# A change to a kernel

A Trainium2 kernel in Tile. Each change is traced through the code before it is run; then its result is given, and at the end why.

## The inputs

From the reference program:

~~~python
kernel_name = 'mk_decoder_preln_d1_seqx_r4_2af991'
~~~

The reference program's inputs, by name, type and shape:

~~~text
x: float32 [4, 512, 512]
ctx_2048: float32 [4, 64, 512]
L0_attn_Wq: float32 [2048, 512]
L0_attn_Wk: float32 [2048, 512]
L0_attn_Wv: float32 [2048, 512]
L0_attn_Wa: float32 [16, 512]
L0_attn_Wb: float32 [16, 512]
L0_attn_Wg: float32 [2048, 512]
L0_attn_Wo: float32 [512, 2048]
L0_attn_cw_q: float32 [2048, 4]
L0_attn_cb_q: float32 [2048]
L0_attn_cw_k: float32 [2048, 4]
L0_attn_cb_k: float32 [2048]
L0_attn_cw_v: float32 [2048, 4]
L0_attn_cb_v: float32 [2048]
L0_attn_A_log: float32 [16]
L0_attn_dt_bias: float32 [16]
L0_attn_norm_w: float32 [2048]
L0_xattn_Wq: float32 [512, 512]
L0_xattn_bq: float32 [512]
L0_xattn_Wkv: float32 [512, 1024]
L0_xattn_bkv: float32 [1024]
L0_xattn_Wp: float32 [512, 512]
L0_xattn_bp: float32 [512]
L0_ffn_ln1_w: float32 [512]
L0_ffn_ln2_w: float32 [512]
L0_ffn_wq: float32 [512, 2048]
L0_ffn_wk: float32 [512, 512]
L0_ffn_wv: float32 [512, 512]
L0_ffn_wo: float32 [2048, 512]
L0_ffn_qnorm_w: float32 [2048]
L0_ffn_knorm_w: float32 [512]
L0_ffn_router_w: float32 [512, 8]
L0_ffn_router_bias: float32 [8]
L0_ffn_wg: float32 [8, 512, 256]
L0_ffn_wu: float32 [8, 512, 256]
L0_ffn_wd: float32 [8, 256, 512]
~~~

## The kernel

This version passes the check below. Parts that the changes do not touch are left out, as marked.

~~~python
from contextlib import ExitStack
import numpy as np
import concourse.bass as bass
import concourse.tile as tile
from concourse import mybir
from concourse._compat import with_exitstack
F32 = mybir.dt.float32
AF = mybir.ActivationFunctionType
ALU = mybir.AluOpType
AX = mybir.AxisListType
PSUM = bass.MemoryType.PSUM
DRAM = bass.MemoryType.DRAM
P = 128
B, S, D = 4, 512, 512
NT = B * S // P
TB = S // P
KD = D // P
H1 = 16
HG = 2
NHG = H1 // HG
VD = H1 * P
M = 256
H2, HD2 = 16, 32
MAGIC = 1.5 * 2.0**23
H3, KV3, RD = 16, 4, 64
# ... lines 26 to 28 left out
C_ID, C_CAUSAL, C_ROPE, C_RANK, N_TAB = 0, 1, 2, 6, 7
def _tables():
    ta, t = np.zeros((P, N_TAB_A, P), np.float32), np.zeros((P, N_TAB, P), np.float32)
    r, c = np.arange(P)[:, None], np.arange(P)[None, :]
# ... lines 33 to 36 left out
    ta[:, C_INV : C_INV + 8] = np.eye(32, dtype=np.float32).reshape(1, 8, P)
    ta[:, C_ID4 : C_ID4 + 4] = (r == c)[:, None, :]
    t[:, C_CAUSAL] = np.where(c <= r, 0.0, MASKED)
    inv = (np.float32(1.0) / np.float32(1e6) ** (np.arange(0, RD, 2, dtype=np.float32) / np.float32(RD))).astype(np.float32)
    ang = (np.arange(S, dtype=np.float32)[:, None] * inv[None, :]).astype(np.float32)
    cos, sin = np.cos(ang), np.sin(ang)
    rope = np.concatenate([cos, cos, -sin, sin], axis=1).reshape(TB, P, P)
    t[:, C_ROPE : C_ROPE + TB] = rope.transpose(1, 0, 2)
    t[:, C_RANK, :NE] = np.arange(NE, 0, -1)
    return ta, t
def row(ap, shape):
    return ap.partition_broadcast(shape[0])
@with_exitstack
def decoder(ctx: ExitStack, tc: tile.TileContext, a: dict, out: bass.AP):
    nc = tc.nc
    x_t = a["x"].rearrange("(i p) d -> p i d", p=P)
    out_t = out.rearrange("(i p) d -> p i d", p=P)
    const = ctx.enter_context(tc.tile_pool(name="const", bufs=1))
    tab = const.tile([P, N_TAB, P], F32, name="tab")
    nc.sync.dma_start(tab, a["tables"])
    ident = tab[:, C_ID, :]
    mhalf = const.tile([P, 64], F32, name="mhalf")
    nc.vector.memset(mhalf, -0.5)
    def over(ap, n):
        return ap.unsqueeze(1).to_broadcast([P, n, ap.shape[1]])
    def along(ap, n):
        return ap.unsqueeze(2).to_broadcast([P, ap.shape[1], n])
    def rsqrt(dst, src, pool, add=0.0, mul=1.0):
        n = src.shape[1]
        t = pool.tile([P, 64], F32, name="rsq")
        nc.vector.tensor_scalar(t[:, :n], src, mul, add, ALU.mult, ALU.add)
        nc.gpsimd.tensor_tensor(dst, t[:, :n], mhalf[:, :n], ALU.pow)
    def layernorm(dst, src, pool):
        n = src.shape[1]
        mv = pool.tile([P, 4, 2], F32, name="ln_mv")
        for i in range(n):
            st = pool.tile([P, 6], F32, name="ln_st")
            nc.vector.bn_stats(st, src[:, i, :])
            nc.vector.bn_aggr(mv[:, i, :], st)
        rs = pool.tile([P, 4], F32, name="ln_rs")
# ... lines 77 to 82 stand in the diff
        keep = st.enter_context(tc.tile_pool(name="a_keep", bufs=1))
        wp = st.enter_context(tc.tile_pool(name="a_w", bufs=1))
        seq = st.enter_context(tc.tile_pool(name="a_seq", bufs=2))
        live = st.enter_context(tc.tile_pool(name="a_live", bufs=6))
        w2 = st.enter_context(tc.tile_pool(name="a_2", bufs=2))
        small = st.enter_context(tc.tile_pool(name="a_small", bufs=4))
        p_b = st.enter_context(tc.tile_pool(name="a_pb", bufs=4, space=PSUM))
        p_s = st.enter_context(tc.tile_pool(name="a_ps", bufs=2, space=PSUM))
        p_o = st.enter_context(tc.tile_pool(name="a_po", bufs=1, space=PSUM))
        tab_a = keep.tile([P, C_INV, P], F32, name="tab_a")
        nc.sync.dma_start(tab_a, a["a_tables"][:, 0:C_INV, :])
        up, ones1 = tab_a[:, C_UP, :], tab_a[:, C_ONE, 0:1]
        id4 = tab_a[:, C_ID4 : C_ID4 + 4, :].rearrange("p a b -> p (a b)")
        pp = keep.tile([P, 256], F32, name="pp")
        nc.sync.dma_start(pp, a["a_chan"])
        cw = pp[:, 0:192].rearrange("p (m h j) -> p m h j", m=3, h=H1)
        cb = pp[:, 192:240].rearrange("p (m h) -> p m h", m=3)
        nw = pp[:, 240:256]
        wab = keep.tile([P, KD, 32], F32, name="wab")
        nc.sync.dma_start(wab, a["a_wab"])
        dtb = keep.tile([P, H1], F32, name="dtb")
        nc.sync.dma_start(dtb, row(a["a_dt"], [P, H1]))
        alog = keep.tile([P, H1], F32, name="alog")
        nc.sync.dma_start(alog, row(a["a_alog"], [P, H1]))
        nc.scalar.activation(alog, alog, AF.Exp)
# ... lines 108 to 110 left out
        at_d = [dram.tile([HG * TB, CH], F32, name=f"at_d{n}") for n in range(SLOTS)]
        inv_d = [[dram.tile([HG * TB, CH], F32, name=f"{k}_d{n}") for k in "tx"] for n in range(2)]
        g_d = dram.tile([B, 2, H1 * TB, P], F32, name="g_d")
        r_d = [dram.tile([HG * TB, P], F32, name=f"r_d{n}") for n in range(SLOTS)]
        with tc.tile_pool(name="a_zero", bufs=1) as zp:
            zero = zp.tile([P, CH // P], F32, name="zero")
            nc.gpsimd.memset(zero, 0.0)
            for t in inv_d:
                for d in t:
                    nc.sync.dma_start(d.rearrange("c (p x) -> p c x", p=P), over(zero, HG * TB))
        elim = [keep.tile([2 * HG * TB * 4] + s, F32, name=n) for n, s in (("iA", [32, 32]), ("iT", [32, 32]), ("iW", [256]))]
        Yd = [keep.tile([P, TB, 64], F32, name=f"Y{n}") for n in range(2)]
# ... lines 123 to 131 left out
        def scale(dst, src, by, p):
            for c in range(TB):
                nc.scalar.activation(dst[:, c, :], src[:, c, :], AF.Identity, scale=by[:, p * TB + c : p * TB + c + 1])
        seqs = {}
        def prologue(b):
            x = []
            for c in range(TB):
                t = w2.tile([P, D], F32, name="x_in")
                nc.sync.dma_start(t, x_t[:, b * TB + c, :])
                x.append(t)
                if c % 2:
                    yield
                layernorm(t.unsqueeze(1), t.unsqueeze(1), small)
                if c == 0:
                    xnT = seq.tile([P, KD, S], F32, name="xnT")
                tp = p_b.tile([P, KD, P], F32, name="pb")
                for kd in range(KD):
                    nc.tensor.transpose(tp[:, kd, :], t[:, kd * P : (kd + 1) * P], ident)
                nc.scalar.copy(xnT[:, :, c * P : (c + 1) * P], tp)
                yield
            pab = p_b.tile([P, TB, 32], F32, name="pb")
            for c in range(TB):
                for kd in range(KD):
                    nc.tensor.matmul(pab[:, c, :], xnT[:, kd, c * P : (c + 1) * P], wab[:, kd, :], start=kd == 0, stop=kd == KD - 1)
            g_a, lg, beta, gam, ngam, gend, gall = (seq.tile([P, H1, TB], F32, name=n) for n in ("g_a", "lg", "beta", "gam", "ngam", "gend", "gall"))
            nc.scalar.activation(beta, pab[:, :, 16:32].rearrange("p i h -> p h i"), AF.Sigmoid)
            nc.vector.tensor_tensor(g_a, pab[:, :, 0:16].rearrange("p i h -> p h i"), along(dtb, TB), ALU.add)
# ... lines 159 to 178 left out
            pg = p_b.tile([P, 3, H1 * TB], F32, name="pb")
# ... lines 180 to 199 left out
            tp = p_b.tile([H1 * TB, 2, P], F32, name="pb")
# ... lines 201 to 217 left out
        def conv(b, hg, p, m, wt, dst):
            h = hg * HG + p
            xnT = seqs[b][0]
            pj = p_b.tile([P, S], F32, name="pb")
# ... lines 222 to 239 left out
        def stage1(m):
# ... lines 241 to 243 left out
            wk, wq = weights.pop((m, 1)), weights.pop((m, 0))
            def rows(n):
# ... lines 246 to 252 left out
            kT, kt = [], []
            ss = small.tile([P, HG * TB], F32, name="ss", bufs=2)
            for p in range(HG):
                t = live.tile([P, S], F32, name="kT")
# ... lines 257 to 261 left out
                tp = p_b.tile([P, TB, P], F32, name="pb")
# ... lines 263 to 286 left out
            for p in range(HG):
                scale(em[p], em[p], ee, p)
                pk = p_b.tile([P, TB, P], F32, name="pb")
# ... lines 290 to 292 left out
                at = w2.tile([P, TB, P], F32, name="at")
# ... lines 294 to 299 left out
            for p in range(HG):
# ... lines 301 to 309 left out
                pq = p_b.tile([P, TB, P], F32, name="pb")
# ... lines 311 to 318 left out
            pss = p_b.tile([P, HG * TB], F32, name="pb")
# ... lines 320 to 322 left out
            rq = small.tile([P, HG * TB], F32, name="rq", bufs=3)
# ... lines 324 to 369 left out
                x = w2.tile([P, TB, P], F32, name="X", bufs=4)
# ... lines 371 to 376 left out
        def stage2_values(m):
            b, hg = divmod(m, NHG)
            nr, rq = keys[m][4:]
            wv, wg = weights.pop((m, 2)), weights.pop((m, 3))
            tp = p_b.tile([HG * TB, P], F32, name="pb")
# ... lines 382 to 385 left out
            v_, gs = [], []
# ... lines 387 to 389 left out
                tp = p_b.tile([P, TB, P], F32, name="pb")
# ... lines 391 to 398 left out
                g = w2.tile([P, S], F32, name="gs", bufs=3)
# ... lines 400 to 408 left out
        def stage3(m):
            b, hg = divmod(m, NHG)
            xnT, beta, gam, ngam, gend, gall = seqs[b]
            kT, kd_, qg, pt, _, _ = keys.pop(m)
            Ts, Xs, ats = inverses.pop(m)
            v_, gs = pairs.pop(m)
            for p in range(HG):
                py = p_b.tile([P, TB, 64], F32, name="pb")
# ... lines 417 to 422 left out
                pt_ = p_b.tile([P, TB, 32], F32, name="pb")
                for c in range(TB):
                    nc.tensor.matmul(pt_[0:32, c, :], Xs[p][:, c, 32:64], Yd[p][:, c, 0:32], start=True, stop=True)
                px = p_b.tile([P, TB, 64], F32, name="pb")
# ... lines 427 to 434 left out
                py = p_b.tile([P, TB, 64], F32, name="pb")
# ... lines 436 to 442 left out
                px = p_b.tile([P, TB, 64], F32, name="pb")
# ... lines 444 to 454 left out
            po = [p_o.tile([P, TB, P], F32, name=f"po{p}") for p in range(HG)]
            for c in range(TB):
                cs = slice(c * P, (c + 1) * P)
                rs = []
                for p in range(HG):
# ... lines 460 to 463 left out
                    pk = p_s.tile([P, P], F32, name="ps")
                    nc.tensor.matmul(pk, kT[p][:, cs], st_[p], start=True, stop=True)
                    r = small.tile([P, P], F32, name="r", bufs=3)
                    nc.vector.scalar_tensor_tensor(r, pk, ngam[:, h, c : c + 1], v_[p][:, c, :], ALU.mult, ALU.add)
                    rs.append(r)
# ... lines 469 to 471 left out
                for p in range(HG):
                    pu = p_s.tile([P, P], F32, name="ps")
                    nc.tensor.matmul(pu, Xs[p][:, c, :], rs[p], start=True, stop=True)
                    u = small.tile([P, P], F32, name="u", bufs=4)
                    nc.scalar.copy(u, pu)
                    us.append(u)
                yield
                nst = list(st_)
                for p in range(HG):
                    h = hg * HG + p
                    if c < TB - 1:
                        pn = p_s.tile([P, P], F32, name="ps")
                        nc.tensor.matmul(pn, kd_[p][:, c, :], us[p], start=True, stop=True)
                        s_ = small.tile([P, P], F32, name="state", bufs=4)
                        if c == 0:
                            nc.scalar.copy(s_, pn)
# ... lines 488 to 490 left out
                for p in range(HG):
                    nc.tensor.matmul(po[p][:, c, :], us[p], pt[p][:, c, :], start=True, stop=c == 0)
                    if c > 0:
                        nc.tensor.matmul(po[p][:, c, :], st_[p], qg[p][:, cs], start=False, stop=True)
# ... lines 495 to 497 left out
            if hg == 0:
                acc[b] = w2.tile([P, S], F32, name="acc", bufs=1)
            for p in range(HG):
                o_ = w2.tile([P, S], F32, name="og", bufs=2)
                nc.vector.scalar_tensor_tensor(o_, chunks(po[p]), nw[:, hg * HG + p : hg * HG + p + 1], gs[p], ALU.mult, ALU.mult)
                og.append(o_)
            for p in range(HG):
                sq = w2.tile([P, S], F32, name="cv", bufs=5)
                nc.vector.tensor_tensor(sq, chunks(po[p]), rb[p], ALU.mult)
# ... lines 507 to 513 left out
        def output(m):
            b, hg = divmod(m, NHG)
            og = outs.pop(m)
            wot = wp.tile([P, HG, D], F32, name="wot", bufs=2)
            nc.sync.dma_start(wot, a["a_wo"][hg])
            for c in range(TB):
                pw = p_b.tile([P, D], F32, name="pb")
                for p in range(HG):
                    nc.tensor.matmul(pw, og[p][:, c * P : (c + 1) * P], wot[:, p, :], start=p == 0, stop=p == HG - 1)
                if hg == 0:
                    xa[c] = w2.tile([P, D], F32, name="xa", bufs=4)
                    nc.vector.tensor_copy(xa[c], pw)
                else:
                    nc.vector.tensor_tensor(xa[c], pw, xa[c], ALU.add)
                yield
            if hg == NHG - 1:
                pq = p_b.tile([P, TB], F32, name="pb")
                for c in range(TB):
                    nc.tensor.matmul(pq[:, c : c + 1], acc[b][:, c * P : (c + 1) * P], ones1, start=True, stop=True)
                rs = small.tile([P, TB], F32, name="a_rs")
                rsqrt(rs, pq, small, add=1e-6, mul=1.0 / VD)
                yield
                for c in range(TB):
                    xr = w2.tile([P, D], F32, name="x_in")
                    nc.sync.dma_start(xr, x_t[:, b * TB + c, :])
# ... lines 539 to 557 stand in the diff
        run(turns((stage2_inverse(0), 2), (stage1(1), 1)), stage2_values(0))
        for m in range(NP):
            rest = []
            if m:
                rest.append((output(m - 1), 1))
            if m + 2 < NP:
                if (m + 2) % NHG == 0:
                    assert (m + 2) // NHG in seqs
                rest.append((stage1(m + 2), 2))
            if m + 1 < NP:
                rest.append((stage2_values(m + 1), 1))
                rest.append((stage2_inverse(m + 1), 2))
            if (m + 4) % NHG == 0 and (m + 4) // NHG < B:
                rest.append((prologue((m + 4) // NHG), 1))
            rest = turns(*rest)
            for _ in stage3(m):
# ... lines 574 to 623 stand in the diff
            s = small.tile([P, H2], F32, name="fq_s")
            r = small.tile([P, H2], F32, name="fq_r")
            v = src.rearrange("p (n w) -> p n w", n=n)
            o = dst.rearrange("p (n w) -> p n w", n=n)
            nc.vector.tensor_reduce(s[:, :n], v, AX.X, ALU.max, apply_absolute_value=True)
            nc.vector.tensor_scalar(s[:, :n], s[:, :n], 1.0 / 127.0, 1e-8, ALU.mult, ALU.max)
            nc.vector.reciprocal(r[:, :n], s[:, :n])
            nc.vector.tensor_tensor(o, v, along(r[:, :n], width), ALU.mult)
            nc.vector.tensor_scalar(dst, dst, MAGIC, MAGIC, ALU.add, ALU.subtract)
            nc.vector.tensor_scalar(dst, dst, 127.0, -127.0, ALU.min, ALU.max)
            nc.gpsimd.tensor_tensor(o, o, along(s[:, :n], width), ALU.mult)
        ctxT = w1.tile([P, KD, M], F32, name="ctxT")
# ... lines 636 to 645 stand in the diff
            nc.vector.tensor_tensor(k, pk, bk, ALU.add)
# ... lines 647 to 655 stand in the diff
            nc.vector.tensor_scalar(v[:, :M], pv[:, :M], bv[:, c : c + 1], None, ALU.add)
            vq = w2.tile([P, D], F32, name="qq")
            quantised(vq[:, :M], v[:, :M], 1, M)
# ... lines 659 to 749 stand in the diff
            nc.scalar.activation(junk, src, AF.Square, accum_out=ss)
            r = small.tile([P, 1], F32, name="rms_r")
# ... lines 752 to 866 stand in the diff
        small = st.enter_context(tc.tile_pool(name="d_small", bufs=4))
        p_b = st.enter_context(tc.tile_pool(name="d_pb", bufs=2, space=PSUM))
        p_o = st.enter_context(tc.tile_pool(name="d_po", bufs=3, space=PSUM))
        ln2 = keep.tile([P, D], F32, name="ln2")
        nc.sync.dma_start(ln2, row(a["d_ln2"], [P, D]))
        rw = keep.tile([P, KD, NE], F32, name="rw")
        nc.sync.dma_start(rw, a["d_rw"].rearrange("(k p) e -> p k e", p=P))
        rb = keep.tile([P, NE], F32, name="rb")
        nc.sync.dma_start(rb, row(a["d_rb"], [P, NE]))
        def expert(e):
            wg = w2.tile([P, KD, NI], F32, name="wg")
            nc.sync.dma_start(wg, a["d_wg"][e].rearrange("(k p) c -> p k c", p=P))
            wu = w2.tile([P, KD, NI], F32, name="wu")
            nc.sync.dma_start(wu, a["d_wu"][e].rearrange("(k p) c -> p k c", p=P))
# ... lines 881 to 886 stand in the diff
        ss = keep.tile([P, NT], F32, name="ss")
        for i in range(NT):
            junk = w2.tile([P, D], F32, name="junk")
            nc.scalar.activation(junk, xs[:, i, :], AF.Square, accum_out=ss[:, i : i + 1])
        rr = keep.tile([P, NT], F32, name="rr")
        rsqrt(rr, ss, small, add=1e-6, mul=1.0 / D)
        for i in range(NT):
            h = w2.tile([P, D], F32, name="h")
            nc.vector.scalar_tensor_tensor(h, xs[:, i, :], rr[:, i : i + 1], ln2, ALU.mult, ALU.mult)
            tp = p_b.tile([P, KD, P], F32, name="pb")
            for kd in range(KD):
                nc.tensor.transpose(tp[:, kd, :], h[:, kd * P : (kd + 1) * P], ident)
            nc.scalar.copy(hT[:, :, i * P : (i + 1) * P], tp)
            for kd in range(KD):
                nc.tensor.matmul(plog[:, i, :], hT[:, kd, i * P : (i + 1) * P], rw[:, kd, :], start=kd == 0, stop=kd == KD - 1)
            x2 = w2.tile([P, D], F32, name="x2")
            nc.sync.dma_start(x2, x2d[i])
            nc.gpsimd.tensor_tensor(xs[:, i, :], xs[:, i, :], x2, ALU.add)
        sig = keep.tile([P, NT, NE], F32, name="sig")
        nc.scalar.activation(sig, plog, AF.Sigmoid)
        key = keep.tile([P, NT, NE], F32, name="key")
        nc.vector.tensor_tensor(key, sig, over(rb, NT), ALU.add)
        comb = keep.tile([P, NT, NE], F32, name="comb")
        hot = keep.tile([P, NT, NE], F32, name="hot")
        m = keep.tile([P, NT], F32, name="m")
        for n in range(2):
            nc.vector.tensor_reduce(m, key, AX.X, ALU.max)
            nc.vector.tensor_tensor(hot, key, along(m, NE), ALU.is_equal)
            nc.vector.tensor_tensor(hot, hot, over(tab[:, C_RANK, 0:NE], NT), ALU.mult)
            nc.vector.tensor_reduce(m, hot, AX.X, ALU.max)
            nc.vector.tensor_tensor(hot, hot, along(m, NE), ALU.is_equal)
# ... lines 918 to 923 left out
        nc.vector.tensor_reduce(m, comb, AX.X, ALU.add)
        nc.vector.reciprocal(m, m)
        nc.vector.tensor_tensor(comb, comb, along(m, NE), ALU.mult)
        for e in range(NE):
# ... lines 928 to 930 left out
            for b in range(B):
                act = w2.tile([P, NI // P, S], F32, name="act")
                for ic in range(NI // P):
                    pg, pu = (p_b.tile([P, S], F32, name=n) for n in ("pg", "pu"))
                    for w, pp_ in ((wg, pg), (wu, pu)):
                        for kd in range(KD):
                            nc.tensor.matmul(pp_, w[:, kd, ic * P : (ic + 1) * P], hT[:, kd, b * S : (b + 1) * S], start=kd == 0, stop=kd == KD - 1)
                    sg = w2.tile([P, S], F32, name="sg")
# ... lines 939 to 941 left out
                for c in range(TB):
                    i = b * TB + c
                    po = p_o.tile([P, D], F32, name="po", bufs=1)
                    for ic in range(NI // P):
                        nc.tensor.matmul(po, act[:, ic, c * P : (c + 1) * P], wd[:, ic, :], start=ic == 0, stop=ic == NI // P - 1)
                    nc.vector.scalar_tensor_tensor(xs[:, i, :], po, comb[:, i, e : e + 1], xs[:, i, :], ALU.mult, ALU.add)
                    if e == NE - 1:
                        nc.sync.dma_start(out_t[:, i, :], xs[:, i, :])
_OUT = (B, S, D)
def _layouts(i):
    def A(v):
        return np.ascontiguousarray(np.asarray(v))
    ta, t = _tables()
    d = {"tables": t, "a_tables": ta, "x": A(i["x"]).reshape(B * S, D)}
    w = np.stack([A(i[f"L0_attn_W{c}"]) for c in "qkvg"])
    d["a_w"] = A(w.reshape(4, NHG, HG * P, KD, P).transpose(1, 4, 0, 3, 2))
    d["a_wo"] = A(A(i["L0_attn_Wo"]).T.reshape(NHG, HG, P, D).transpose(0, 2, 1, 3))
    ab = np.concatenate([A(i["L0_attn_Wa"]), A(i["L0_attn_Wb"])])
    d["a_wab"] = A(ab.reshape(32, KD, P).transpose(2, 1, 0))
    cw = np.stack([A(i[f"L0_attn_cw_{c}"]) for c in "qkv"]).reshape(3, H1, P, 4)
# ... lines 962 to 971 left out
    d.update(b_bk=bkv[:D], b_bv=bkv[D:].reshape(KD, P).T)
    f = {n: i[f"L0_ffn_{n}"] for n in ("wq", "wk", "wv", "wo", "qnorm_w", "knorm_w", "ln1_w", "ln2_w", "router_w", "router_bias", "wg", "wu", "wd")}
    d.update(c_wq=f["wq"], c_wk=f["wk"], c_wv=f["wv"], c_wo=f["wo"], c_qn=f["qnorm_w"], c_kn=f["knorm_w"], c_ln1=f["ln1_w"])
# ... lines 975 to 993 left out
~~~

## The check

Each version is built for the chip and then run in the instruction-level simulator with its race detector on. The run must end, and the outputs must be finite and agree with the reference within bounds. A version can fail by a data race, a semaphore race, a deadlock, NaN or inf, wrong values, a read of memory that it has not written, or a refusal by the build. The simulator fills memory that was never written with NaN and refuses most reads of bytes that still belong to an earlier tile. Tile gives a tile its slot at its first write; tiles of one tag take their slots in the order in which the code first writes them, while other ready work may be reordered; a deadlock over slots is found when the kernel is built.

## Change 1, to the kernel above

~~~diff
--- before.py
+++ after.py
@@ -77,6 +77,19 @@
         rsqrt(rs[:, :n], mv[:, :n, 1], pool, add=1e-5)
         for i in range(n):
             nc.vector.tensor_scalar(dst[:, i, :], src[:, i, :], mv[:, i, 0:1], rs[:, i : i + 1], ALU.subtract, ALU.mult)
+    def run(*gs):
+        for g in gs:
+            for _ in g:
+                pass
+    def turns(*gs):
+        gs = [(g, n) for g, n in gs if g is not None]
+        while gs:
+            left = []
+            for g, n in gs:
+                if all(next(g, gs) is not gs for _ in range(n)):
+                    left.append((g, n))
+            gs = left
+            yield
     dram = ctx.enter_context(tc.tile_pool(name="dram", bufs=1, space=DRAM))
     x1d = dram.tile([NT, P, D], F32, name="x1d")
     with ExitStack() as st:
@@ -539,19 +552,6 @@
                     nc.vector.scalar_tensor_tensor(xr, xa[c], rs[:, c : c + 1], xr, ALU.mult, ALU.add)
                     nc.sync.dma_start(x1d[b * TB + c], xr)
                     yield
-        def run(*gs):
-            for g in gs:
-                for _ in g:
-                    pass
-        def turns(*gs):
-            gs = [(g, n) for g, n in gs if g is not None]
-            while gs:
-                left = []
-                for g, n in gs:
-                    if all(next(g, gs) is not gs for _ in range(n)):
-                        left.append((g, n))
-                gs = left
-                yield
         NP = B * NHG
         load_weights(0, 1, 0, 2, 3)
         run(prologue(0), stage1(0))
@@ -574,50 +574,39 @@
                 next(rest, None)
             run(rest)
         run(output(NP - 1))
-    stream = ctx.enter_context(tc.tile_pool(name="stream", bufs=1))
-    xs = stream.tile([P, NT, D], F32, name="xs")
-    for i in range(NT):
-        nc.sync.dma_start(xs[:, i, :], x1d[i])
-    cw_st = ctx.enter_context(ExitStack())
-    wc = cw_st.enter_context(tc.tile_pool(name="c_w", bufs=1))
-    c_wq = wc.tile([P, KD, H3 * P], F32, name="c_wq")
-    c_wk = wc.tile([P, KD, KV3 * P], F32, name="c_wk")
-    c_wv = wc.tile([P, KD, KV3 * P], F32, name="c_wv")
-    c_wo = wc.tile([P, H3, D], F32, name="c_wo")
     x2d = dram.tile([NT, P, D], F32, name="x2d")
+    x3d = dram.tile([NT, P, D], F32, name="x3d")
     with ExitStack() as st:
         keep = st.enter_context(tc.tile_pool(name="b_keep", bufs=1))
         small = st.enter_context(tc.tile_pool(name="b_small", bufs=4))
+        p_b = st.enter_context(tc.tile_pool(name="b_pb", bufs=3, space=PSUM))
+        p_s = st.enter_context(tc.tile_pool(name="b_ps", bufs=2, space=PSUM))
+        p_1 = st.enter_context(tc.tile_pool(name="b_p1", bufs=1, space=PSUM))
         prep = st.enter_context(ExitStack())
         w1 = prep.enter_context(tc.tile_pool(name="b_1", bufs=1))
         w2 = prep.enter_context(tc.tile_pool(name="b_prep", bufs=2))
-        p_s = st.enter_context(tc.tile_pool(name="b_ps", bufs=1, space=PSUM))
-        p_b = st.enter_context(tc.tile_pool(name="b_pb", bufs=2, space=PSUM))
-        p_o = st.enter_context(tc.tile_pool(name="b_po", bufs=1, space=PSUM))
-        p_a = st.enter_context(tc.tile_pool(name="b_pa", bufs=1, space=PSUM))
         wkv = w1.tile([P, KD, 2 * D], F32, name="wkv")
         ctx_s = w1.tile([P, 2, D], F32, name="ctx_s")
         nc.sync.dma_start(ctx_s, a["ctx"].rearrange("(k p) d -> p k d", p=P))
         nc.sync.dma_start(wkv, a["b_wkv"].rearrange("(k p) c -> p k c", p=P))
+        bk = w1.tile([P, D], F32, name="bk")
+        nc.sync.dma_start(bk, row(a["b_bk"], [P, D]))
+        bv = w1.tile([P, KD], F32, name="bv")
+        nc.sync.dma_start(bv, a["b_bv"])
         wq = keep.tile([P, KD, D], F32, name="wq")
         nc.sync.dma_start(wq, a["b_wq"].rearrange("(k p) c -> p k c", p=P))
         wpj = keep.tile([P, KD, D], F32, name="wpj")
         nc.sync.dma_start(wpj, a["b_wp"].rearrange("(k p) c -> p k c", p=P))
-        bq = keep.tile([P, D], F32, name="bq")
-        nc.sync.dma_start(bq, row(a["b_bq"], [P, D]))
-        bk = keep.tile([P, D], F32, name="bk")
-        nc.sync.dma_start(bk, row(a["b_bk"], [P, D]))
-        bp = keep.tile([P, D], F32, name="bp")
-        nc.sync.dma_start(bp, row(a["b_bp"], [P, D]))
-        bv = keep.tile([P, KD], F32, name="bv")
-        nc.sync.dma_start(bv, a["b_bv"])
-        for t, n in ((c_wq, "c_wq"), (c_wk, "c_wk"), (c_wv, "c_wv"), (c_wo, "c_wo")):
-            nc.sync.dma_start(t, a[n].rearrange("(k p) c -> p k c", p=P))
-        def transposed(src, pool, name):
+        rows = {}
+        for n, src, w in (("bq", "b_bq", D), ("bp", "b_bp", D), ("ln1", "c_ln1", D), ("qw", "c_qn", H3 * P), ("kw", "c_kn", KV3 * P)):
+            rows[n] = keep.tile([P, w], F32, name=n)
+            nc.sync.dma_start(rows[n], row(a[src], [P, w]))
+        bq, bp, ln1, qw, kw = rows.values()
+        def transposed(src, pool, name, bufs=2):
             tp = p_b.tile([P, KD, P], F32, name="pb")
             for kd in range(KD):
                 nc.tensor.transpose(tp[:, kd, :], src[:, kd * P : (kd + 1) * P], ident)
-            t = pool.tile([P, KD, P], F32, name=name)
+            t = pool.tile([P, KD, P], F32, name=name, bufs=bufs)
             nc.scalar.copy(t, tp)
             return t
         def quantised(dst, src, n, width):
@@ -636,10 +625,10 @@
         for kt in range(2):
             t = transposed(ctx_s[:, kt, :], w2, "xT")
             nc.vector.tensor_copy(ctxT[:, :, kt * P : (kt + 1) * P], t)
-        kT = keep.tile([P, KD, M], F32, name="kT")
-        val = keep.tile([P, 2, D], F32, name="val")
+        x_kT = keep.tile([P, KD, M], F32, name="x_kT")
+        x_val = keep.tile([P, 2, D], F32, name="x_val")
         for kt in range(2):
-            pk = p_o.tile([P, D], F32, name="po")
+            pk = p_b.tile([P, D], F32, name="pb")
             for kd in range(KD):
                 nc.tensor.matmul(pk, ctxT[:, kd, kt * P : (kt + 1) * P], wkv[:, kd, 0:D], start=kd == 0, stop=kd == KD - 1)
             k = w2.tile([P, D], F32, name="xn")
@@ -647,9 +636,9 @@
             kq = w2.tile([P, D], F32, name="qq")
             quantised(kq, k, H2, HD2)
             t = transposed(kq, w2, "xT")
-            nc.vector.tensor_copy(kT[:, :, kt * P : (kt + 1) * P], t)
+            nc.vector.tensor_copy(x_kT[:, :, kt * P : (kt + 1) * P], t)
         for c in range(KD):
-            pv = p_o.tile([P, D], F32, name="po")
+            pv = p_b.tile([P, D], F32, name="pb")
             for kd in range(KD):
                 nc.tensor.matmul(pv[:, :M], wkv[:, kd, D + c * P : D + (c + 1) * P], ctxT[:, kd, :], start=kd == 0, stop=kd == KD - 1)
             v = w2.tile([P, D], F32, name="xn")
@@ -659,91 +648,11 @@
             tp = p_b.tile([P, KD, P], F32, name="pb")
             for kt in range(2):
                 nc.tensor.transpose(tp[:, kt, :], vq[:, kt * P : (kt + 1) * P], ident)
-            nc.scalar.copy(val[:, :, c * P : (c + 1) * P], tp[:, 0:2, :])
+            nc.scalar.copy(x_val[:, :, c * P : (c + 1) * P], tp[:, 0:2, :])
         prep.close()
         w2 = st.enter_context(tc.tile_pool(name="b_2", bufs=2))
-        def queries(i):
-            xn = w2.tile([P, D], F32, name="xn")
-            layernorm(xn.unsqueeze(1), xs[:, i : i + 1, :], small)
-            xT = transposed(xn, w2, "xT")
-            pq = p_o.tile([P, D], F32, name="po")
-            for kd in range(KD):
-                nc.tensor.matmul(pq, xT[:, kd, :], wq[:, kd, :], start=kd == 0, stop=kd == KD - 1)
-            q = w2.tile([P, D], F32, name="q")
-            nc.vector.tensor_tensor(q, pq, bq, ALU.add)
-            nc.scalar.mul(q, q, float(1.0 / np.sqrt(np.float32(HD2))))
-            qq = w2.tile([P, D], F32, name="qq")
-            quantised(qq, q, H2, HD2)
-            return transposed(qq, w2, "qT")
-        def probabilities(qT, cc, ssum):
-            ps = p_s.tile([P, 4, 2, M], F32, name="ps")
-            for c in range(2):
-                for j in range(4):
-                    r = slice(j * HD2, (j + 1) * HD2)
-                    nc.tensor.matmul(ps[:, j, c, :], qT[r, 2 * cc + c, :], kT[r, 2 * cc + c, :], start=True, stop=True)
-            nm = small.tile([P, 8], F32, name="nm")
-            nc.vector.tensor_reduce(nm, ps.rearrange("p j c m -> p (j c) m"), AX.X, ALU.max, negate=True)
-            e = w2.tile([P, 8, M], F32, name="e")
-            for n in range(8):
-                h = (2 * cc + n % 2) * 4 + n // 2
-                nc.scalar.activation(e[:, n, :], ps[:, n // 2, n % 2, :], AF.Exp, bias=nm[:, n : n + 1], accum_out=ssum[:, h : h + 1])
-            ef = e.rearrange("p n m -> p (n m)")
-            nc.gpsimd.tensor_scalar(ef, ef, 255.0, MAGIC, ALU.mult, ALU.add)
-            return e
-        def weighted(e, cc, pa):
-            for m in range(4):
-                tp = p_b.tile([P, 4, P], F32, name="pb")
-                for n in range(2):
-                    for kt in range(2):
-                        nc.tensor.transpose(tp[:, 2 * n + kt, :], e[:, 2 * m + n, kt * P : (kt + 1) * P], ident)
-                eT = w2.tile([P, 4, P], F32, name="eT", bufs=3)
-                nc.vector.tensor_scalar(eT, tp, MAGIC, None, ALU.subtract)
-                for n in range(2):
-                    h = (2 * cc + n) * 4 + m
-                    for kt in range(2):
-                        nc.tensor.matmul(pa[:, h * HD2 : (h + 1) * HD2], eT[:, 2 * n + kt, :], val[:, kt, h * HD2 : (h + 1) * HD2], start=kt == 0, stop=kt == 1)
-        qT = queries(0)
-        ssum = small.tile([P, H2], F32, name="ssum")
-        e = probabilities(qT, 0, ssum)
-        for i in range(NT):
-            pa = p_a.tile([P, D], F32, name="pa")
-            e1 = probabilities(qT, 1, ssum)
-            if i + 1 < NT:
-                qT = queries(i + 1)
-            weighted(e, 0, pa)
-            if i + 1 < NT:
-                ssum_next = small.tile([P, H2], F32, name="ssum")
-                e = probabilities(qT, 0, ssum_next)
-            weighted(e1, 1, pa)
-            nc.vector.tensor_scalar(ssum, ssum, 255.0, None, ALU.mult)
-            nc.vector.reciprocal(ssum, ssum)
-            at = w2.tile([P, D], F32, name="q")
-            nc.vector.tensor_tensor(at.rearrange("p (h d) -> p h d", h=H2), pa.rearrange("p (h d) -> p h d", h=H2), along(ssum, HD2), ALU.mult)
-            aT = transposed(at, w2, "xT")
-            pw = p_o.tile([P, D], F32, name="po")
-            for kd in range(KD):
-                nc.tensor.matmul(pw, aT[:, kd, :], wpj[:, kd, :], start=kd == 0, stop=kd == KD - 1)
-            x2 = w2.tile([P, D], F32, name="x2")
-            nc.vector.tensor_tensor(x2, pw, bp, ALU.add)
-            nc.gpsimd.tensor_tensor(x2, x2, xs[:, i, :], ALU.add)
-            nc.sync.dma_start(x2d[i], x2)
-            layernorm(xs[:, i : i + 1, :], x2.unsqueeze(1), small)
-            if i + 1 < NT:
-                ssum = ssum_next
-    with ExitStack() as st:
-        keep = st.enter_context(tc.tile_pool(name="c_keep", bufs=1))
-        w2 = st.enter_context(tc.tile_pool(name="c_2", bufs=2))
-        small = st.enter_context(tc.tile_pool(name="c_small", bufs=4))
-        p_s = st.enter_context(tc.tile_pool(name="c_ps", bufs=2, space=PSUM))
-        p_b = st.enter_context(tc.tile_pool(name="c_pb", bufs=2, space=PSUM))
-        p_o = st.enter_context(tc.tile_pool(name="c_po", bufs=2, space=PSUM))
-        ln1 = keep.tile([P, D], F32, name="ln1")
-        nc.sync.dma_start(ln1, row(a["c_ln1"], [P, D]))
-        qw = keep.tile([P, H3 * P], F32, name="qw")
-        nc.sync.dma_start(qw, row(a["c_qn"], [P, H3 * P]))
-        kw = keep.tile([P, KV3 * P], F32, name="kw")
-        nc.sync.dma_start(kw, row(a["c_kn"], [P, KV3 * P]))
-        SC = float(1.0 / np.sqrt(P))
+        wc = st.enter_context(tc.tile_pool(name="c_w", bufs=3))
+        SC2 = 1.0 / P
         def rms(src, n):
             ss = small.tile([P, 1], F32, name="rms_s")
             junk = w2.tile([P, D], F32, name="junk", bufs=1)
@@ -752,115 +661,233 @@
             rsqrt(r, ss, small, add=1e-6, mul=1.0 / n)
             return r
         def rope(t, n, c):
-            v = t.rearrange("p (h d) -> p h d", h=n)
+            u = t.rearrange("p (h d) -> p h d", h=n)
             ang = tab[:, C_ROPE + c, :]
-            t1 = w2.tile([P, 8, RD], F32, name="rope_c", bufs=1)
-            t2 = w2.tile([P, 8, RD], F32, name="rope_s", bufs=1)
+            t1 = w2.tile([P, 4, RD], F32, name="rope_c")
+            t2 = w2.tile([P, 4, RD], F32, name="rope_s")
             hd = RD // 2
-            for h0 in range(0, n, 8):
-                m = min(8, n - h0)
-                u = v[:, h0 : h0 + m, :]
-                nc.gpsimd.tensor_tensor(t2[:, :m, 0:hd], u[:, :, hd:RD], over(ang[:, RD : RD + hd], m), ALU.mult)
-                nc.gpsimd.tensor_tensor(t2[:, :m, hd:RD], u[:, :, 0:hd], over(ang[:, RD + hd : 2 * RD], m), ALU.mult)
-                nc.vector.tensor_tensor(t1[:, :m, :], u[:, :, 0:RD], over(ang[:, 0:RD], m), ALU.mult)
-                nc.vector.tensor_tensor(u[:, :, 0:RD], t1[:, :m, :], t2[:, :m, :], ALU.add)
-        kv = {}
+            nc.gpsimd.tensor_tensor(t2[:, :n, 0:hd], u[:, :, hd:RD], over(ang[:, RD : RD + hd], n), ALU.mult)
+            nc.gpsimd.tensor_tensor(t2[:, :n, hd:RD], u[:, :, 0:hd], over(ang[:, RD + hd : 2 * RD], n), ALU.mult)
+            nc.vector.tensor_tensor(t1[:, :n, :], u[:, :, 0:RD], over(ang[:, 0:RD], n), ALU.mult)
+            nc.vector.tensor_tensor(u[:, :, 0:RD], t1[:, :n, :], t2[:, :n, :], ALU.add)
+        hTs = {}
+        def cross(i):
+            xi = w2.tile([P, D], F32, name="xi")
+            nc.sync.dma_start(xi, x1d[i])
+            yield
+            xn = w2.tile([P, D], F32, name="xn", bufs=1)
+            layernorm(xn.unsqueeze(1), xi.unsqueeze(1), small)
+            yield
+            xT = transposed(xn, w2, "xT")
+            yield
+            pq = p_b.tile([P, D], F32, name="pb")
+            for kd in range(KD):
+                nc.tensor.matmul(pq, xT[:, kd, :], wq[:, kd, :], start=kd == 0, stop=kd == KD - 1)
+            q = w2.tile([P, D], F32, name="xq", bufs=1)
+            nc.vector.tensor_tensor(q, pq, bq, ALU.add)
+            yield
+            nc.scalar.mul(q, q, float(1.0 / np.sqrt(np.float32(HD2))))
+            qq = w2.tile([P, D], F32, name="qq", bufs=1)
+            quantised(qq, q, H2, HD2)
+            yield
+            yield
+            qT = transposed(qq, w2, "x_qT")
+            yield
+            ssum = small.tile([P, H2], F32, name="ssum", bufs=2)
+            pa = p_1.tile([P, D], F32, name="pa")
+            def weighted(e, hs):
+                tp = p_b.tile([P, 4, P], F32, name="pb")
+                for n in range(2):
+                    for kt in range(2):
+                        nc.tensor.transpose(tp[:, 2 * n + kt, :], e[:, n, kt * P : (kt + 1) * P], ident)
+                eT = w2.tile([P, 4, P], F32, name="x_eT")
+                nc.vector.tensor_scalar(eT, tp, MAGIC, None, ALU.subtract)
+                yield
+                for n, h in enumerate(hs):
+                    for kt in range(2):
+                        nc.tensor.matmul(pa[:, h * HD2 : (h + 1) * HD2], eT[:, 2 * n + kt, :], x_val[:, kt, h * HD2 : (h + 1) * HD2], start=kt == 0, stop=kt == 1)
+            before = None
+            for n in range(0, H2, 2):
+                hs = (n, n + 1)
+                ps = p_1.tile([P, 2, M], F32, name="x_ps")
+                for m, h in enumerate(hs):
+                    r = slice(h % 4 * HD2, (h % 4 + 1) * HD2)
+                    nc.tensor.matmul(ps[:, m, :], qT[r, h // 4, :], x_kT[r, h // 4, :], start=True, stop=True)
+                nm = small.tile([P, 2], F32, name="nm")
+                nc.vector.tensor_reduce(nm, ps, AX.X, ALU.max, negate=True)
+                e = w2.tile([P, 2, M], F32, name="x_e", bufs=3)
+                for m, h in enumerate(hs):
+                    nc.scalar.activation(e[:, m, :], ps[:, m, :], AF.Exp, bias=nm[:, m : m + 1], accum_out=ssum[:, h : h + 1])
+                ef = e.rearrange("p n m -> p (n m)")
+                nc.gpsimd.tensor_scalar(ef, ef, 255.0, MAGIC, ALU.mult, ALU.add)
+                yield
+                if before:
+                    yield from weighted(*before)
+                before = (e, hs)
+            nc.vector.tensor_scalar(ssum, ssum, 255.0, None, ALU.mult)
+            nc.vector.reciprocal(ssum, ssum)
+            yield
+            yield from weighted(*before)
+            at = w2.tile([P, D], F32, name="xn", bufs=1)
+            nc.vector.tensor_tensor(at.rearrange("p (h d) -> p h d", h=H2), pa.rearrange("p (h d) -> p h d", h=H2), along(ssum, HD2), ALU.mult)
+            yield
+            aT = transposed(at, w2, "xT")
+            yield
+            pw = p_b.tile([P, D], F32, name="pb")
+            for kd in range(KD):
+                nc.tensor.matmul(pw, aT[:, kd, :], wpj[:, kd, :], start=kd == 0, stop=kd == KD - 1)
+            x2 = w2.tile([P, D], F32, name="x2")
+            nc.vector.tensor_tensor(x2, pw, bp, ALU.add)
+            nc.gpsimd.tensor_tensor(x2, x2, xi, ALU.add)
+            nc.sync.dma_start(x2d[i], x2)
+            yield
+            x3 = w2.tile([P, D], F32, name="x3")
+            layernorm(x3.unsqueeze(1), x2.unsqueeze(1), small)
+            nc.sync.dma_start(x3d[i], x3)
+            yield
+            r = rms(x3, D)
+            h = w2.tile([P, D], F32, name="xn", bufs=1)
+            nc.vector.scalar_tensor_tensor(h, x3, r, ln1, ALU.mult, ALU.mult)
+            yield
+            hTs[i] = transposed(h, w2, "hT", bufs=3)
+            yield
+        kv, qs = {}, {}
+        chunk_q = [(a["c_wk"], 0), (a["c_wv"], 0)] + [(a["c_wq"], g * D) for g in range(4)]
+        ahead_q, ahead_o = [], []
+        def load_q(n):
+            w, c0 = chunk_q[n % len(chunk_q)]
+            t = wc.tile([P, KD, D], F32, name="c_q")
+            nc.sync.dma_start(t, w[:, c0 : c0 + D].rearrange("(k p) c -> p k c", p=P))
+            ahead_q.append(t)
+        def load_o(n):
+            t = wc.tile([P, 4, D], F32, name="c_o", bufs=2)
+            nc.sync.dma_start(t, a["c_wo"][n % 4 * D : (n % 4 + 1) * D].rearrange("(k p) c -> p k c", p=P))
+            ahead_o.append(t)
         def qkv(i):
             c = i % TB
+            hT = hTs.pop(i)
+            def project(n):
+                w = ahead_q.pop(0)
+                pj = p_b.tile([P, D], F32, name="pb")
+                for kd in range(KD):
+                    nc.tensor.matmul(pj, hT[:, kd, :], w[:, kd, :], start=kd == 0, stop=kd == KD - 1)
+                if 6 * i + n + 3 < 6 * NT:
+                    load_q(6 * i + n + 3)
+                return pj
+            def channels(t, dst):
+                tp = p_b.tile([P, 4, P], F32, name="pb")
+                for n in range(4):
+                    nc.tensor.transpose(tp[:, n, :], t[:, n * P : (n + 1) * P], ident)
+                nc.scalar.copy(dst, tp)
             kT, val = (w2.tile([P, KV3, P], F32, name=n, bufs=TB + 1) for n in ("kT", "val"))
             kv[i] = (kT, val)
-            r = rms(xs[:, i, :], D)
-            h = w2.tile([P, D], F32, name="h", bufs=1)
-            nc.vector.scalar_tensor_tensor(h, xs[:, i, :], r, ln1, ALU.mult, ALU.mult)
-            tp = p_b.tile([P, KD, P], F32, name="pb")
-            for kd in range(KD):
-                nc.tensor.transpose(tp[:, kd, :], h[:, kd * P : (kd + 1) * P], ident)
-            hT = w2.tile([P, KD, P], F32, name="hT", bufs=1)
-            nc.scalar.copy(hT, tp)
-            def project(w, c0):
-                pj = p_o.tile([P, D], F32, name="po")
-                for kd in range(KD):
-                    nc.tensor.matmul(pj, hT[:, kd, :], w[:, kd, c0 : c0 + D], start=kd == 0, stop=kd == KD - 1)
-                return pj
-            pk = project(c_wk, 0)
+            pk = project(0)
             rk = rms(pk, KV3 * P)
             kk = w2.tile([P, KV3 * P], F32, name="kk", bufs=1)
             nc.vector.scalar_tensor_tensor(kk, pk, rk, kw, ALU.mult, ALU.mult)
+            yield
             rope(kk, KV3, c)
-            pv = project(c_wv, 0)
+            pv = project(1)
             nc.scalar.copy(val.rearrange("p g d -> p (g d)"), pv)
-            q = w2.tile([P, H3 * P], F32, name="q", bufs=1)
+            yield
+            channels(kk, kT)
             sq = small.tile([P, 4], F32, name="sq")
+            before = None
+            qT = []
             for g in range(4):
-                pq = project(c_wq, g * D)
+                pq = project(2 + g)
                 junk = w2.tile([P, D], F32, name="junk", bufs=1)
                 nc.scalar.activation(junk, pq, AF.Square, accum_out=sq[:, g : g + 1])
-                nc.vector.tensor_copy(q[:, g * D : (g + 1) * D], pq)
+                q = w2.tile([P, D], F32, name="q")
+                nc.vector.tensor_tensor(q, pq, qw[:, g * D : (g + 1) * D], ALU.mult)
+                rope(q, 4, c)
+                yield
+                if before is not None:
+                    qT.append(w2.tile([P, 4, P], F32, name="qT", bufs=7))
+                    channels(before, qT[-1])
+                    yield
+                before = q
             rq = small.tile([P, 1], F32, name="rq")
             nc.vector.tensor_reduce(rq, sq, AX.X, ALU.add)
-            rsqrt(rq, rq, small, add=1e-6, mul=1.0 / (H3 * P))
-            nc.vector.scalar_tensor_tensor(q, q, rq, qw, ALU.mult, ALU.mult)
-            rope(q, H3, c)
-            tp = p_b.tile([P, KV3, P], F32, name="pb")
-            for g in range(KV3):
-                nc.tensor.transpose(tp[:, g, :], kk[:, g * P : (g + 1) * P], ident)
-            nc.scalar.copy(kT, tp)
-            qT = w2.tile([P, H3, P], F32, name="qT")
-            for g in range(4):
-                tp = p_b.tile([P, 4, P], F32, name="pb")
-                for n in range(4):
-                    nc.tensor.transpose(tp[:, n, :], q[:, (4 * g + n) * P : (4 * g + n + 1) * P], ident)
-                nc.scalar.copy(qT[:, 4 * g : 4 * g + 4, :], tp)
-            return qT
-        qT = qkv(0)
-        for i in range(NT):
+            rsqrt(rq, rq, small, add=1e-6 / SC2, mul=1.0 / (H3 * P) / SC2)
+            yield
+            qT.append(w2.tile([P, 4, P], F32, name="qT", bufs=7))
+            channels(before, qT[-1])
+            qs[i] = (qT, rq)
+        def attention(i):
             c = i % TB
             tiles = [kv[k] for k in range(i - c, i + 1)]
             nk = (c + 1) * P
-            nextq = None
+            qT, rq = qs.pop(i)
             oT = w2.tile([P, H3, P], F32, name="oT", bufs=1)
-            def scores(hp):
-                ps = p_s.tile([P, 2, S], F32, name="ps")
-                for n in range(2):
-                    for k, (kT, _) in enumerate(tiles):
-                        nc.tensor.matmul(ps[:, n, k * P : (k + 1) * P], qT[:, 2 * hp + n, :], kT[:, hp // 2, :], start=True, stop=True)
-                diag = ps[:, :, nk - P : nk]
-                nc.vector.tensor_tensor(diag, diag, over(tab[:, C_CAUSAL, :], 2), ALU.add)
-                nm = small.tile([P, 2], F32, name="nm")
-                nc.vector.tensor_reduce(nm, ps[:, :, :nk], AX.X, ALU.max, negate=True)
-                nc.vector.tensor_scalar(nm, nm, SC, None, ALU.mult)
-                e = w2.tile([P, 2, S], F32, name="e")
-                es = small.tile([P, 2], F32, name="es")
-                for n in range(2):
-                    nc.scalar.activation(e[:, n, :nk], ps[:, n, :nk], AF.Exp, bias=nm[:, n : n + 1], scale=SC, accum_out=es[:, n : n + 1])
+            both = 2 if c < 2 else 1
+            def scores(g, out):
+                e = w2.tile([P, 4, S], F32, name="e")
+                es = small.tile([P, 4], F32, name="es")
+                nm = small.tile([P, 4], F32, name="nm")
+                for n in range(0, 4, both):
+                    ps = p_s.tile([P, both, S // both], F32, name="ps")
+                    for m in range(both):
+                        for k, (kT, _) in enumerate(tiles):
+                            nc.tensor.matmul(ps[:, m, k * P : (k + 1) * P], qT[g][:, n + m, :], kT[:, g, :], start=True, stop=True)
+                    diag = ps[:, :, nk - P : nk]
+                    nc.vector.tensor_tensor(diag, diag, over(tab[:, C_CAUSAL, :], both), ALU.add)
+                    nc.vector.tensor_reduce(nm[:, n : n + both], ps[:, :, :nk], AX.X, ALU.max, negate=True)
+                    nc.vector.tensor_scalar(nm[:, n : n + both], nm[:, n : n + both], rq, None, ALU.mult)
+                    for m in range(both):
+                        nc.scalar.activation(e[:, n + m, :nk], ps[:, m, :nk], AF.Exp, bias=nm[:, n + m : n + m + 1], scale=rq, accum_out=es[:, n + m : n + m + 1])
+                    yield
                 nc.vector.reciprocal(es, es)
-                for n in range(2):
+                for n in range(4):
                     nc.vector.tensor_scalar(e[:, n, :nk], e[:, n, :nk], es[:, n : n + 1], None, ALU.mult)
-                return e
-            e = scores(0)
-            for hp in range(H3 // 2):
-                e_next = scores(hp + 1) if hp + 1 < H3 // 2 else None
-                po = p_o.tile([P, 2, P], F32, name="po")
-                for k0 in range(0, c + 1, 2):
-                    m = min(2, c + 1 - k0)
-                    tp = p_b.tile([P, 2, 2, P], F32, name="pb")
-                    for k in range(m):
-                        for n in range(2):
-                            nc.tensor.transpose(tp[:, k, n, :], e[:, n, (k0 + k) * P : (k0 + k + 1) * P], ident)
-                    eT = w2.tile([P, 2, 2, P], F32, name="eT")
-                    nc.scalar.copy(eT[:, :m], tp[:, :m])
-                    for k in range(m):
-                        nc.tensor.matmul(po, tiles[k0 + k][1][:, hp // 2, :], eT[:, k], start=k0 + k == 0, stop=k0 + k == c)
-                nc.vector.tensor_copy(oT[:, 2 * hp : 2 * hp + 2, :], po)
-                e = e_next
-                if hp == 4 and i + 1 < NT:
-                    nextq = qkv(i + 1)
-            pw = p_o.tile([P, D], F32, name="po")
-            for h in range(H3):
-                nc.tensor.matmul(pw, oT[:, h, :], c_wo[:, h, :], start=h == 0, stop=h == H3 - 1)
-            nc.vector.tensor_tensor(xs[:, i, :], pw, xs[:, i, :], ALU.add)
-            qT = nextq
-    cw_st.close()
+                out.append(e)
+                yield
+            def values(g, e):
+                po = p_1.tile([P, 4, P], F32, name="po")
+                for k, (_, val) in enumerate(tiles):
+                    tp = p_b.tile([P, 4, P], F32, name="pb")
+                    for n in range(4):
+                        nc.tensor.transpose(tp[:, n, :], e[:, n, k * P : (k + 1) * P], ident)
+                    eT = w2.tile([P, 4, P], F32, name="eT")
+                    nc.scalar.copy(eT, tp)
+                    yield
+                    nc.tensor.matmul(po, val[:, g, :], eT, start=k == 0, stop=k == c)
+                nc.vector.tensor_copy(oT[:, 4 * g : 4 * g + 4, :], po)
+                yield
+            es = []
+            yield from scores(0, es)
+            for g in range(4):
+                if g < 3:
+                    yield from scores(g + 1, es)
+                yield from values(g, es.pop(0))
+            x3 = w2.tile([P, D], F32, name="x3_in")
+            nc.sync.dma_start(x3, x3d[i])
+            pw = p_1.tile([P, D], F32, name="po")
+            for n in range(4):
+                w = ahead_o.pop(0)
+                for m in range(4):
+                    nc.tensor.matmul(pw, oT[:, 4 * n + m, :], w[:, m, :], start=n + m == 0, stop=n + m == 6)
+                if 4 * i + n + 2 < 4 * NT:
+                    load_o(4 * i + n + 2)
+                yield
+            nc.vector.tensor_tensor(x3, pw, x3, ALU.add)
+            nc.sync.dma_start(x3d[i], x3)
+        for n in range(3):
+            load_q(n)
+        for n in range(2):
+            load_o(n)
+        run(turns((cross(0), 1), (cross(1), 1)))
+        run(qkv(0))
+        for i in range(NT):
+            rest = []
+            if i + 1 < NT:
+                rest.append((qkv(i + 1), 1))
+            if i + 2 < NT:
+                rest.append((cross(i + 2), 2))
+            rest = turns(*rest)
+            for _ in attention(i):
+                next(rest, None)
+            run(rest)
     with ExitStack() as st:
         keep = st.enter_context(tc.tile_pool(name="d_keep", bufs=1))
         w2 = st.enter_context(tc.tile_pool(name="d_2", bufs=2))
@@ -881,6 +908,9 @@
             wd = w2.tile([P, NI // P, D], F32, name="wd")
             nc.sync.dma_start(wd, a["d_wd"][e].rearrange("(k p) c -> p k c", p=P))
             return wg, wu, wd
+        xs = keep.tile([P, NT, D], F32, name="xs")
+        for i in range(NT):
+            nc.sync.dma_start(xs[:, i, :], x3d[i])
         weights = expert(0)
         hT = keep.tile([P, KD, NT * P], F32, name="hT")
         plog = p_o.tile([P, NT, NE], F32, name="plog", bufs=1)
~~~

### Trace

1. The hunks, in order.
 - `run` and `turns` move up to the body of `decoder`, same text.
 - The resident `xs` stream and the resident `c_w` weights go. `x3d` (DRAM) is added, and the PSUM pools become `b_pb` 3, `b_ps` 2 and `b_p1` 1.
 - `bk`, `bv` move to `b_1`; `ln1`, `qw`, `kw` come in through `rows`; `transposed` gets `bufs=2`.
 - `x_kT`, `x_val` are renamed, and the prep projections use tag `pb`.
 - `queries`/`probabilities`/`weighted` become the generator `cross(i)`, with tags `xi`, `xn`, `x_ps`, `x_e`, `x_eT`, `pa`.
 - `qkv` and `attention` become generators. Weights stream through `c_q` (3) and `c_o` (2), and `rq` is folded into the Exp scale.
 - The driver is `run(turns((cross(0), 1), (cross(1), 1)))`, then the loop over `i`.
 - The last phase loads `xs` from `x3d`.

2. Moved helpers. `run(...)` and `turns(...)` are called only after their new definitions, and neither closes over a local of the first block. Stage A is unchanged by the move.

3. PSUM space. `pb` is [P, 512] fp32, one 2 KiB bank, times 3. `ps` is `[P, both, S // both]`, 512 fp32 in either form, times 2. In `p_1`, `pa`, `x_ps` (2 x 256 fp32) and `po` take one bank each. 3 + 2 + 3 = 8 banks, and the Trainium skill's PSUM page gives eight. It fits exactly.

4. SBUF space, main part of the block, in KiB per partition.
 - `b_keep`: `wq` 8, `wpj` 8, `bq` 2, `bp` 2, `ln1` 2, `qw` 8, `kw` 2, `x_kT` 4, `x_val` 4 = 40.
 - `c_w`: 3 x 8 + 2 x 8 = 40.
 - `b_2`: `xi` 4, `xn` 2, `xT` 4, `xq` 2, `qq` 2, `x_qT` 4, `x_eT` 4, `x_e` 6, `x2` 4, `x3` 4, `hT` 6, `junk` 2, rope 4, `kT` 10, `val` 10, `kk` 2, `q` 4, `qT` 14, `oT` 8, `e` 16, `eT` 4, `x3_in` 4 = 120.
 - `const`: 3584 + 256 bytes.
 - `b_small`, padded to 32 bytes a tile: `rsq` 1024, `fq_s`/`fq_r` 512, `ln_mv`/`ln_st`/`ln_rs` 384, `rms_s`/`rms_r` 256, `ssum`/`nm`/`sq`/`rq`/`es` 640 = 2816.
 In bytes: 200 x 1024 = 204800, + 3840 + 2816 = 211456. The Trainium skill's SBUF page gives about 208 KiB usable, which is 212992. It fits by about 1.5 KiB, provided no left-out line adds another tile.

5. Does the scale survive the folding? `rq = rsqrt((sum/(H3*P) + 1e-6) * P)`, that is 1/sqrt(P) times the reciprocal rms. `qw` is multiplied in before `rope`, and a per-row scalar commutes with the rotation. `nm` is minus the row maximum times `rq`, and Exp takes `scale=rq`. The softmax is the former one.

6. Streamed weights. `load_q(0..2)`, then `project(n)` uses chunk 6i+n and loads 6i+n+3. At i=0, n=0, chunk 3 takes the slot of chunk 0, whose last matmul is already written above it. At i=15, n=3, the test 96 < 96 stops it. `c_o`: chunk 4i+n+2 follows the use of 4i+n; the stop is at 64. `stop=n + m == 6` holds only for n=3, m=3, and `start` only for 0, 0, so the group of 16 is right.

7. Single-buffer `xn` under the paired start. `cross(0)` writes xn#1, `cross(1)` wants xn#2 one turn later, and the transposes that read xn#1 are written after that. Does anything needed to release xn#1 wait on xn#2? The transposes need only xn#1 and the first `pb` tile, which precedes the `pb` tile of `cross(1)`. Work that is ready may be reordered, so this closes.

8. Single-buffer `pa` under the paired start. The lines:
 `pa = p_1.tile([P, D], F32, name="pa")` with `p_1` at `bufs=1`;
 first write: `nc.tensor.matmul(pa[:, h * HD2 : ...], eT[...], x_val[...])` in `weighted`;
 last read: the `tensor_tensor` into `at`, after all eight pairs of heads.
 Call the two tiles pa(0) and pa(1). The first matmul of `cross(0)` precedes that of `cross(1)`, so pa(0) gets the bank. pa(1) can have its first write only once `at` of `cross(0)` has been computed, which needs `weighted` for all eight pairs of `cross(0)`. What does `cross(1)` hold meanwhile?

9. The turns by hand from the first scores.
 - Turn a: c0 scores 1; c1 scores 1.
 - Turn b: c0 scores 2; c1 scores 2.
 (The `yield` follows the Exp block; `before` is None in the first trip, so the second scores come next.)
 - The generator then enters `weighted` for pair 1. Turn c: c0 transposes and writes eT(0,1); c1 does so for eT(1,1).
 - Turn d: c0 matmuls pair 1 into pa(0), scores 3; c1 has its pair-1 matmuls into pa(1), scores 3.
 - Turn e: eT(0,2), then eT(1,2).
 - Turn f: pair-2 matmuls of each, scores 4.
 - Turn g: eT(0,3), then eT(1,3).
 The order of `x_eT` first writes is (0,1), (1,1), (0,2), (1,2), (0,3), ...

10. Slots of `x_eT`. `eT = w2.tile([P, 4, P], F32, name="x_eT")` in a pool of `bufs=2` has two slots.
 - eT(0,1) takes slot 0 and eT(1,1) slot 1.
 - The matmuls of eT(0,1) go into pa(0), which is live, so slot 0 comes free and eT(0,2) takes it.
 - eT(0,2) is read into pa(0) and slot 0 is free again; eT(1,2) is next of its tag and takes it.
 - Both slots now hold tiles of `cross(1)`. Their only readers are matmuls into pa(1).
 - eT(0,3) needs a slot, so it waits for eT(1,1) or eT(1,2) to be read, hence for pa(1), hence for the release of pa(0), hence for pair 3 of `cross(0)`, which reads eT(0,3).

11. Can reordering break the cycle? eT(0,3) cannot overtake eT(1,2), because tiles of one tag are first written in code order. Even if it could, eT(1,1) would still hold one slot for pa(1). Could the matmuls of `cross(1)` go early? They need the `pa` bank, which has one buffer. Could pa(0) be released early? `at` reads all of `pa.rearrange(...)`, so all sixteen heads are required. No timing enters, so the cycle closes on every schedule.

12. Is lockstep real? `turns` with weights 1 and 1 steps each generator once per turn, and both bodies have the same yields. Neither can finish before the other has reached `weighted`. In the later loop only one `cross` is open at a time, since `run(rest)` drains it, so the fault is confined to the paired start.

13. Remaining places. `hT` has 3 buffers with at most two or three live. Each `x3d[i]` is written by `cross(i)`, read into `x3_in`, rewritten, and then read into `xs`, all under the same names. `x_kT` and `x_val` are filled before `prep.close()`. `x_ps` and `x_e` of either generator are released by reductions, Exps and transposes that need no `pa`. Nothing else fails earlier.

14. Weighing. The narrow SBUF sum fits, the arithmetic agrees, and the weight streams close. The `pa`/`x_eT` cycle in the very first `cross` pair is certain and lies in slot allocation, so the build should find it before any instruction is simulated. The forecast is a deadlock over slots.

Verdict before the run: it deadlocks (chance of passing: 4 in 100).

### Result

The version deadlocked.

~~~text
DeadlockException: Deadlock detected!
Tile c_q_18189 (needed by I-18190, InstDMACopy from kernel.py::760) is waiting for a slot of tag 'c_q' (without tag= or offset=, a tile's tag is its name) of pool 'c_w' (bufs=3); all of that tag's slots are held by c_q_17666, c_q_17668, c_q_17670.
Tile c_o_18859 (needed by I-18860, InstDMACopy from kernel.py::764) is waiting for a slot of tag 'c_o' (without tag= or offset=, a tile's tag is its name) of pool 'c_w' (bufs=2); all of that tag's slots are held by c_o_17672, c_o_17674.
Tile xi_18352 (needed by I-18353, InstDMACopy from kernel.py::676) is waiting for a slot of tag 'xi' (without tag= or offset=, a tile's tag is its name) of pool 'b_2' (bufs=2); all of that tag's slots are held by xi_17676, xi_17678.
Tile pa_17776 (needed by I-17831, InstMatmult from kernel.py::708) is waiting for a slot of tag 'pa' (without tag= or offset=, a tile's tag is its name) of pool 'b_p1' (bufs=1); all of that tag's slots are held by pa_17765.
Tile x_eT_17889 (needed by I-17890, InstTensorScalarPtr from kernel.py::704) is waiting for a slot of tag 'x_eT' (without tag= or offset=, a tile's tag is its name) of pool 'b_2' (bufs=2); all of that tag's slots are held by x_eT_17816, x_eT_17856.
Tile pb_17931 (needed by I-17932, InstMatmult from kernel.py::702) is waiting for a slot of tag 'pb' (without tag= or offset=, a tile's tag is its name) of pool 'b_pb' (bufs=3); all of that tag's slots are held by pb_17884, pb_17891, pb_17924.
Tile x_ps_17955 (needed by I-17956, InstMatmult from kernel.py::715) is waiting for a slot of tag 'x_ps' (without tag= or offset=, a tile's tag is its name) of pool 'b_p1' (bufs=1); all of that tag's slots are held by x_ps_17942.
Tile x_e_17947 (needed by I-17948, InstActivation from kernel.py::720) is waiting for a slot of tag 'x_e' (without tag= or offset=, a tile's tag is its name) of pool 'b_2' (bufs=3); all of that tag's slots are held by x_e_17880, x_e_17907, x_e_17920.
[cut]
~~~

## Trying a fix

Steps 8 to 10 found this: pa_17776 waits for pa_17765, and x_eT_17889 waits while x_eT_17816 and x_eT_17856 hold both slots. All eight banks are taken, so the paired start must go: cross(0) first, then cross(1).

~~~diff
--- before.py
+++ after.py
@@ -877,5 +877,5 @@
         for n in range(2):
             load_o(n)
-        run(turns((cross(0), 1), (cross(1), 1)))
+        run(cross(0), cross(1))
         run(qkv(0))
         for i in range(NT):
~~~

All matmuls of cross(0) into `pa`, and the read into `at`, now precede the first `x_eT` of cross(1) in code, so no slot wait points forward. Space totals do not change. The loop already keeps one cross open. The remaining risk is a hidden fault: neighbouring heads write one `x_ps` bank from different 32-row groups, SBUF fits by about 1.5 KiB, and the later interleaving has not yet been built. A pass is likelier than not. Chance of passing: 80 in 100.

The patched version failed with a data race.

~~~text
PsumBankConflict: PSUM bank conflict (core 0): PE WRITE(x_ps_17722) and the earlier PE WRITE(x_ps_17722) both use PSUM bank 6, partitions 0-31, and nothing orders them: the earlier instruction is PE instruction #5185 and engine PE is only synchronized with PE instructions through #5184. PSUM collision: two Tensor Engine matmuls from different row tiles (stationary operands at SBUF partitions 0 and 32, tiling mode 32x128) write the same PSUM bank quadrant (partitions 0-127 and 0-127) without ordering. The PE array runs different row tiles of one tiling mode concurrently; on trn2 this is NRT error 1004 (PSUM_COLLISION) at 4 or more fp32 columns per matmul and silently wrong sums at 1-2 columns. Order the two with a semaphore wait, or put them on different banks. (neuron-cc's scheduler fences such pairs, in a pass concourse does not run; Tile serializes the accesses to each PSUM bank.)
[cut]
~~~

### A second try, on top of the first

The run shows that the slot fault is gone: the build ended, and a fault that the deadlock hid now shows. Both writes are to x_ps_17722, in bank 6. In `cross`, `hs = (n, n + 1)` puts two heads in one `x_ps` bank, and `r` starts at `h % 4 * HD2`. For the first pair that is partition 0 for head 0 and 32 for head 1, the message's two row tiles, with nothing between the matmuls. The replaced lines wrote `ps[:, j, c, :]` with `r` taken from `j`, so one bank held one row tile. The repair has to do the same. No bank is free for a second tile, so each pair takes heads `h` and `h + 4`, which share `h % 4`. The printed `pa` matmuls and transposes read all 128 partitions.

~~~diff
--- before.py
+++ after.py
@@ -709,5 +709,6 @@
             before = None
             for n in range(0, H2, 2):
-                hs = (n, n + 1)
+                h0 = n // 8 * 8 + n // 2 % 4
+                hs = (h0, h0 + 4)
                 ps = p_1.tile([P, 2, M], F32, name="x_ps")
                 for m, h in enumerate(hs):
~~~

The eight pairs become (0, 4), (1, 5), (2, 6), (3, 7), (8, 12), (9, 13), (10, 14) and (11, 15), so every head comes once. `ssum`, `pa` and `x_val` are indexed by `h`, so results stay in place. The next pair waits until the Exps have read the single `x_ps` buffer. Tile counts and space are unchanged. A later phase may still hide a race, which keeps the chance below certainty. Chance of passing: 86 in 100.

The patched version passed the check.

The run confirms both repairs together in the simulator; the patched version was not run on a chip, and the head pairing was not tested alone. The patch cures both faults. It gives up the alternating order of `cross(0)` and `cross(1)` in code. Two words were too strong. "must go": a start that keeps `cross(1)` out of `weighted` meanwhile also avoids the cycle. "has to do the same": the message also offers "a semaphore wait".

## Why change 1 failed

Two rules decide the case. The check's text gives the first: tiles of one tag are first written in code order. Before the change, one loop wrote all `pa` matmuls of trip `i` before those of the next, so no later `pa` tile's matmuls stood among them. The Trainium skill's PSUM page gives the second: different row tiles may not write one bank at the same time. Tile leaves two TensorE writes to one tile, with no other engine's access between them, to queue order, which does not separate different row tiles of one tiling mode.

On a chip. The build stops while the instructions are being ordered, so no program exists and nothing reaches a chip.

The trace in hindsight. Steps 8 to 11 decided the slot fault and hold, except for one aside in step 11. That `eT(1,1)` would still hold one slot does not help the argument: if `eT(0,3)` could overtake `eT(1,2)`, the other slot would still serve the tiles of `cross(0)`. The code order of first writes is what closes the cycle. Step 7 is slightly off: `cross(1)` writes its `xn` in the same turn as `cross(0)`, not one turn later. The transposes still come after both, so its conclusion stands. Step 13's "transposes that need no `pa`" holds only directly: those transposes need `pb`, which is released through `x_eT`, so `x_ps` and `x_e` stall as well. Step 4 rested on left-out lines adding no tile. The patched version's pass settles that the space and arithmetic doubts were harmless in the simulator. The trace missed the second fault: step 3 counted banks, but no step asked which row tiles write the `x_ps` bank.

To carry over. When generators are interleaved, list every tile that stays live across their yields. If that tag has fewer buffers than the open generators hold tiles of it at once, follow a short shared tag in first-write order to see whether the blocked generator takes the slots that the holder needs to finish. When matmuls with few rows share a PSUM bank, also compare the start partitions of their operands, and where these differ, check that a wait orders the matmuls.
